# Renaming of the per-batch ordinal variables in the vector program of `last_layers`

A Trainium2 kernel in raw Bass, reviewed for correctness before it was run.

## The reference

~~~python
import numpy as np
import jax
import jax.numpy as jnp
def _softmax(x, axis=-1):
    return jax.nn.softmax(x, axis=axis)
def _gelu(x):
    return jax.nn.gelu(x, approximate=True)
def _silu(x):
    return jax.nn.silu(x)
def _sigmoid(x):
    return jax.nn.sigmoid(x)
def _layernorm(x, axis=-1, eps=1e-05):
    m = jnp.mean(x, axis=axis, keepdims=True)
    v = jnp.var(x, axis=axis, keepdims=True)
    return (x - m) / jnp.sqrt(v + eps)
def _scatter_add(tgt, idx, src, axis=0):
    return tgt.at[idx].add(src)
def _segment_sum(src, seg, n):
    return jax.ops.segment_sum(src, seg, n)
kernel_name = 'mk_adj_resnorm_d4_adj_r2_d67095'
def setup_inputs(seed: int=0):
    np.random.seed(seed)
    _w = jnp.asarray
    def _rec_inputs():
        import jax
        import jax.numpy as jnp
        _gk = jax.random.key(seed)
        x = 7.22e-05 + 1 * jax.random.normal(jax.random.fold_in(_gk, 1), (64, 128, 512), jnp.float32)
        _a = jax.random.bernoulli(jax.random.fold_in(_gk, 2), 0.03125, (128, 128))
        _a = jnp.logical_or(_a, jnp.swapaxes(_a, -1, -2))
        _a = jnp.logical_or(_a, jnp.eye(128, dtype=bool))
        _af = _a.astype(jnp.float32)
        _af = _af * jax.random.uniform(jax.random.fold_in(_gk, 3), (128, 128), jnp.float32, 0.05, 0.108252)
        adj = _af
        return (x, adj)
    x, adj = _rec_inputs()
    def _L0_gnn_setup():
        import jax, jax.numpy as jnp
        import numpy as np
        def _ada_gcn(xn, weight, bias):
            N, B, L = xn.shape
            x_norm = xn / jnp.maximum(jnp.linalg.norm(xn, axis=-1, keepdims=True), 1e-12)
            mean_sim = jnp.einsum('nbl,mbl->nm', x_norm, x_norm) / B
            k = max(int(N * 0.3), 1)
            _, idx = jax.lax.top_k(mean_sim, k + 1)
            rows = jnp.arange(N)[:, None]
            non_self = idx != rows
            order = jnp.cumsum(non_self.astype(jnp.int32), axis=1) - 1
            keep = non_self & (order < k)
            mask = jnp.zeros((N, N), dtype=bool).at[jnp.broadcast_to(rows, idx.shape), idx].set(keep)
            A = jnp.where(mask, mean_sim, jnp.zeros((), mean_sim.dtype))
            deg = A.sum(axis=0)
            dinv = jnp.where(deg > 0, jax.lax.rsqrt(deg), jnp.zeros((), deg.dtype))
            An = dinv[:, None] * A * dinv[None, :]
            xw = jnp.einsum('nbl,lo->nbo', xn, weight)
            out = jnp.einsum('sd,sbl->dbl', An, xw) + bias
            return out
        key = jax.random.key(seed)
        k1, k2 = jax.random.split(key)
        B, L, N = (32, 128, 512)
        x = jax.random.normal(k1, (B, L, N), dtype=jnp.float32)
        limit = float(np.sqrt(6.0 / (L + L)))
        weight = jax.random.uniform(k2, (L, L), dtype=jnp.float32, minval=-limit, maxval=limit)
        bias = jnp.zeros((L,), dtype=jnp.float32)
        return {'x': x, 'weight': weight, 'bias': bias}
    _L0_gnn_all = _L0_gnn_setup()
    _L0_gnn_in = {k: v for k, v in _L0_gnn_all.items() if k in ('bias',)}
    del _L0_gnn_all
    def _L1_gnn_setup():
        import jax, jax.numpy as jnp
        import numpy as np
        EPS = 1e-08
        def _row_stochastic_causal(A, causal_mask):
            A = A * causal_mask
            deg = jnp.maximum(A.sum(axis=-1, keepdims=True), EPS)
            return A / deg
        key = jax.random.key(seed)
        k = jax.random.split(key, 5)
        B, N, D = (4, 1024, 512)
        s = 1.0 / np.sqrt(D)
        h = jax.random.normal(k[0], (B, N, D), dtype=jnp.float32)
        W_lang = jax.random.normal(k[1], (D, D), dtype=jnp.float32) * s
        W_grav = jax.random.normal(k[2], (D, D), dtype=jnp.float32) * s
        W_V = jax.random.normal(k[3], (D, D), dtype=jnp.float32) * s
        W_O = jax.random.normal(k[4], (D, D), dtype=jnp.float32) * s
        causal_mask = jnp.tril(jnp.ones((N, N), dtype=jnp.float32))
        gate_logit = jnp.zeros((), jnp.float32)
        log_sigma = jnp.zeros((), jnp.float32)
        return {'h': h, 'causal_mask': causal_mask, 'W_lang': W_lang, 'W_grav': W_grav, 'W_V': W_V, 'W_O': W_O, 'gate_logit': gate_logit, 'log_sigma': log_sigma}
    _L1_gnn_all = _L1_gnn_setup()
    _L1_gnn_in = {k: v for k, v in _L1_gnn_all.items() if k in ('W_lang', 'W_grav', 'W_V', 'W_O', 'gate_logit', 'log_sigma')}
    del _L1_gnn_all
    def _L2_gnn_setup():
        import jax, jax.numpy as jnp
        import numpy as np
        def _ada_gcn(xn, weight, bias):
            N, B, L = xn.shape
            x_norm = xn / jnp.maximum(jnp.linalg.norm(xn, axis=-1, keepdims=True), 1e-12)
            mean_sim = jnp.einsum('nbl,mbl->nm', x_norm, x_norm) / B
            k = max(int(N * 0.3), 1)
            _, idx = jax.lax.top_k(mean_sim, k + 1)
            rows = jnp.arange(N)[:, None]
            non_self = idx != rows
            order = jnp.cumsum(non_self.astype(jnp.int32), axis=1) - 1
            keep = non_self & (order < k)
            mask = jnp.zeros((N, N), dtype=bool).at[jnp.broadcast_to(rows, idx.shape), idx].set(keep)
            A = jnp.where(mask, mean_sim, jnp.zeros((), mean_sim.dtype))
            deg = A.sum(axis=0)
            dinv = jnp.where(deg > 0, jax.lax.rsqrt(deg), jnp.zeros((), deg.dtype))
            An = dinv[:, None] * A * dinv[None, :]
            xw = jnp.einsum('nbl,lo->nbo', xn, weight)
            out = jnp.einsum('sd,sbl->dbl', An, xw) + bias
            return out
        key = jax.random.key(seed)
        k1, k2 = jax.random.split(key)
        B, L, N = (32, 128, 512)
        x = jax.random.normal(k1, (B, L, N), dtype=jnp.float32)
        limit = float(np.sqrt(6.0 / (L + L)))
        weight = jax.random.uniform(k2, (L, L), dtype=jnp.float32, minval=-limit, maxval=limit)
        bias = jnp.zeros((L,), dtype=jnp.float32)
        return {'x': x, 'weight': weight, 'bias': bias}
    _L2_gnn_all = _L2_gnn_setup()
    _L2_gnn_in = {k: v for k, v in _L2_gnn_all.items() if k in ('bias',)}
    del _L2_gnn_all
    def _L3_gnn_setup():
        import jax, jax.numpy as jnp
        import numpy as np
        DIM = 199
        K_HOP = 3
        def _khop_support(n, k):
            A = np.eye(n, dtype=np.float64)
            idx = np.arange(n)
            A[idx, (idx + 1) % n] = 1.0
            A[(idx + 1) % n, idx] = 1.0
            S = np.linalg.matrix_power(A, k)
            return (S > 0).astype(np.float32)
        key = jax.random.key(seed)
        kx, kk = jax.random.split(key)
        batch, n, f = (128, DIM, 512)
        x = jax.random.normal(kx, (batch, n, f), dtype=jnp.float32)
        support = jnp.asarray(_khop_support(n, K_HOP))
        limit = float(np.sqrt(6.0 / (n + n)))
        kernel = jax.random.uniform(kk, (n, n), minval=-limit, maxval=limit, dtype=jnp.float32)
        bias = jnp.zeros((f,), dtype=jnp.float32)
        return {'x': x, 'support': support, 'kernel': kernel, 'bias': bias}
    _L3_gnn_all = _L3_gnn_setup()
    _L3_gnn_in = {k: v for k, v in _L3_gnn_all.items() if k in ('bias',)}
    del _L3_gnn_all
    return {'x': x, 'adj': adj, 'L0_gnn_bias': _L0_gnn_in['bias'], 'L1_gnn_W_lang': _L1_gnn_in['W_lang'], 'L1_gnn_W_grav': _L1_gnn_in['W_grav'], 'L1_gnn_W_V': _L1_gnn_in['W_V'], 'L1_gnn_W_O': _L1_gnn_in['W_O'], 'L1_gnn_gate_logit': _L1_gnn_in['gate_logit'], 'L1_gnn_log_sigma': _L1_gnn_in['log_sigma'], 'L2_gnn_bias': _L2_gnn_in['bias'], 'L3_gnn_bias': _L3_gnn_in['bias']}
def reference(x, adj, L0_gnn_bias, L1_gnn_W_lang, L1_gnn_W_grav, L1_gnn_W_V, L1_gnn_W_O, L1_gnn_gate_logit, L1_gnn_log_sigma, L2_gnn_bias, L3_gnn_bias):
    import jax
    import jax.numpy as jnp
    def _L0_gnn_ref(x, weight, bias):
        import jax, jax.numpy as jnp
        import numpy as np
        def _ada_gcn(xn, weight, bias):
            N, B, L = xn.shape
            x_norm = xn / jnp.maximum(jnp.linalg.norm(xn, axis=-1, keepdims=True), 1e-12)
            mean_sim = jnp.einsum('nbl,mbl->nm', x_norm, x_norm) / B
            k = max(int(N * 0.3), 1)
            _, idx = jax.lax.top_k(mean_sim, k + 1)
            rows = jnp.arange(N)[:, None]
            non_self = idx != rows
            order = jnp.cumsum(non_self.astype(jnp.int32), axis=1) - 1
            keep = non_self & (order < k)
            mask = jnp.zeros((N, N), dtype=bool).at[jnp.broadcast_to(rows, idx.shape), idx].set(keep)
            A = jnp.where(mask, mean_sim, jnp.zeros((), mean_sim.dtype))
            deg = A.sum(axis=0)
            dinv = jnp.where(deg > 0, jax.lax.rsqrt(deg), jnp.zeros((), deg.dtype))
            An = dinv[:, None] * A * dinv[None, :]
            xw = jnp.einsum('nbl,lo->nbo', xn, weight)
            out = jnp.einsum('sd,sbl->dbl', An, xw) + bias
            return out
        xn = jnp.transpose(x, (2, 0, 1))
        num_levels = 1
        for _ in range(num_levels):
            xn = _ada_gcn(xn, weight, bias)
        return jnp.transpose(xn, (1, 2, 0))
    def _L1_gnn_ref(h, causal_mask, W_lang, W_grav, W_V, W_O, gate_logit, log_sigma):
        import jax, jax.numpy as jnp
        import numpy as np
        EPS = 1e-08
        def _row_stochastic_causal(A, causal_mask):
            A = A * causal_mask
            deg = jnp.maximum(A.sum(axis=-1, keepdims=True), EPS)
            return A / deg
        z_l = jnp.einsum('bnd,ed->bne', h, W_lang)
        z_g = jnp.einsum('bnd,ed->bne', h, W_grav)
        v = jnp.einsum('bnd,ed->bne', h, W_V)
        N = h.shape[-2]
        not_eye = 1.0 - jnp.eye(N, dtype=h.dtype)
        zn = z_l / jnp.maximum(jnp.linalg.norm(z_l, axis=-1, keepdims=True), EPS)
        A_l = jnp.maximum(jnp.einsum('bnd,bmd->bnm', zn, zn), 0.0) * not_eye
        sq = jnp.sum(z_g * z_g, axis=-1, keepdims=True)
        d2 = jnp.maximum(sq + jnp.swapaxes(sq, -1, -2) - 2.0 * jnp.einsum('bnd,bmd->bnm', z_g, z_g), 0.0)
        sigma = jnp.exp(log_sigma)
        A_g = jnp.exp(-d2 / (2.0 * sigma * sigma)) * not_eye
        K_l = _row_stochastic_causal(A_l, causal_mask)
        K_g = _row_stochastic_causal(A_g, causal_mask)
        w_l = jax.nn.sigmoid(gate_logit)
        K = w_l * K_l + (1.0 - w_l) * K_g
        out = jnp.einsum('bnm,bmd->bnd', K, v)
        return jnp.einsum('bnd,ed->bne', out, W_O)
    def _L2_gnn_ref(x, weight, bias):
        import jax, jax.numpy as jnp
        import numpy as np
        def _ada_gcn(xn, weight, bias):
            N, B, L = xn.shape
            x_norm = xn / jnp.maximum(jnp.linalg.norm(xn, axis=-1, keepdims=True), 1e-12)
            mean_sim = jnp.einsum('nbl,mbl->nm', x_norm, x_norm) / B
            k = max(int(N * 0.3), 1)
            _, idx = jax.lax.top_k(mean_sim, k + 1)
            rows = jnp.arange(N)[:, None]
            non_self = idx != rows
            order = jnp.cumsum(non_self.astype(jnp.int32), axis=1) - 1
            keep = non_self & (order < k)
            mask = jnp.zeros((N, N), dtype=bool).at[jnp.broadcast_to(rows, idx.shape), idx].set(keep)
            A = jnp.where(mask, mean_sim, jnp.zeros((), mean_sim.dtype))
            deg = A.sum(axis=0)
            dinv = jnp.where(deg > 0, jax.lax.rsqrt(deg), jnp.zeros((), deg.dtype))
            An = dinv[:, None] * A * dinv[None, :]
            xw = jnp.einsum('nbl,lo->nbo', xn, weight)
            out = jnp.einsum('sd,sbl->dbl', An, xw) + bias
            return out
        xn = jnp.transpose(x, (2, 0, 1))
        num_levels = 1
        for _ in range(num_levels):
            xn = _ada_gcn(xn, weight, bias)
        return jnp.transpose(xn, (1, 2, 0))
    def _L3_gnn_ref(x, support, kernel, bias):
        import jax, jax.numpy as jnp
        import numpy as np
        DIM = 199
        K_HOP = 3
        def _khop_support(n, k):
            A = np.eye(n, dtype=np.float64)
            idx = np.arange(n)
            A[idx, (idx + 1) % n] = 1.0
            A[(idx + 1) % n, idx] = 1.0
            S = np.linalg.matrix_power(A, k)
            return (S > 0).astype(np.float32)
        W = support * kernel
        out = jnp.einsum('bnf,nm->bmf', x, W)
        out = out + bias
        return out
    x = _layernorm(x + _L0_gnn_ref(x, adj, L0_gnn_bias), axis=-1)
    x = _layernorm(x + _L1_gnn_ref(x, adj, L1_gnn_W_lang, L1_gnn_W_grav, L1_gnn_W_V, L1_gnn_W_O, L1_gnn_gate_logit, L1_gnn_log_sigma), axis=-1)
    x = _layernorm(x + _L2_gnn_ref(x, adj, L2_gnn_bias), axis=-1)
    x = _layernorm(x + _L3_gnn_ref(x, adj, adj, L3_gnn_bias), axis=-1)
    return x
_drawn_inputs = setup_inputs
def setup_inputs(seed=0):
    import zlib
    import numpy as np
    out = dict(_drawn_inputs(seed))
    spreads = {'L0_gnn_bias': (0.0, 0.1), 'L2_gnn_bias': (0.0, 0.1), 'L3_gnn_bias': (0.0, 0.1)}
    factors = {}
    for name, (base, spread) in spreads.items():
        noise = np.random.default_rng([zlib.crc32(name.encode()), seed]).standard_normal(out[name].shape)
        drawn = base * np.exp(spread * noise) if base else spread * noise
        out[name] = jnp.asarray(drawn.astype(out[name].dtype))
    for name, factor in factors.items():
        out[name] = (out[name] * factor).astype(out[name].dtype)
    return out
~~~

## The kernel before

This version passed the check below.

Parts that the change does not touch are left out, as marked.

~~~python
from contextlib import ExitStack
from itertools import count
import numpy as np
import concourse.bass as bass
from concourse import mybir
F32 = mybir.dt.float32
F32R = mybir.dt.float32r
ALU = mybir.AluOpType
ACT = mybir.ActivationFunctionType
AX = mybir.AxisListType
P = 128
N = 512
CH = N // P
GRP = 4
SGRP = 8
TOP = max(int(N * 0.3), 1)
LN_EPS = 1e-5
NORM_EPS = 1e-12
EPS = 1e-8
NEVER = -2.0 ** 126
CHOSEN = -2.0 ** 127
TRI = [0, 512, 896, 1152]
TRI_W = 1280
SERIAL = count()
# ... lines 25 to 28 left out
def scope(nc, ctx):
    own = lambda name: f"{name}_{next(SERIAL)}"
    sb = lambda name, shape, dt=F32: ctx.enter_context(nc.sbuf_tensor(own(name), shape, dt))
    ps = lambda name, shape=(P, 512): ctx.enter_context(nc.psum_tensor(own(name), list(shape), F32))
    taken = []
    def sem(name):
        taken.append(nc.alloc_semaphore(own(name)))
# ... lines 36 to 558 left out
HILO = [(0, 0), (0, 1), (1, 0)]
def gnn_layer_pair(nc, s, x, out, u_l, u_g, wov, n2):
    nb = x.shape[0]
    groups = nb // GRP
    with ExitStack() as ctx:
# ... lines 564 to 589 left out
        xw_made, xw_hi_ok, xw_lo_ok, l0_made = (sem(n) for n in ("xw_made", "xw_hi_ok", "xw_lo_ok", "l0_made"))
        ya_ok, st_a_ok, rs_a_ok, xa_ok, xb_ok = (
            sem(n) for n in ("ya_ok", "st_a_ok", "rs_a_ok", "xa_ok", "xb_ok"))
        ht_made, ht_hi_ok, ht_lo_ok = (sem(n) for n in ("ht_made", "ht_hi_ok", "ht_lo_ok"))
        y_made, y_hi_ok, y_lo_ok = (sem(n) for n in ("y_made", "y_hi_ok", "y_lo_ok"))
# ... lines 595 to 599 left out
        kt_made, kt_hi_ok, kt_lo_ok, l1_made = (sem(n) for n in ("kt_made", "kt_hi_ok", "kt_lo_ok", "l1_made"))
        yb_ok, st_b_ok, rs_b_ok, xo_ok, sq_ok = (
            sem(n) for n in ("yb_ok", "st_b_ok", "rs_b_ok", "xo_ok", "sq_ok"))
        sq_hi_ok, sq_lo_ok = sem("sq_hi_ok"), sem("sq_lo_ok")
        cf_ok, sg_ok = sem("cf_ok"), sem("sg_ok")
# ... lines 605 to 616 left out
        def _(sp):
# ... lines 618 to 621 left out
            def turn(gp, ga):
                for kind, i in (("store", 0), ("store", 1), ("load", 0), ("store", 2), ("store", 3),
                                ("load", 1), ("load", 2), ("load", 3)):
                    if kind == "load" and ga is not None:
                        at = sp.snap(GRP * (ga + 1) + i)
                        sp.wait_ge(ya_ok, GRP * ga + i + 1)
                        load(at, i)
                    elif kind == "store" and gp is not None:
# ... lines 630 to 648 left out
        def _(pe):
            def turn(gp, g, ga):
                def hturn(i):
# ... lines 652 to 654 left out
                    elif i == 1:
                        pe.wait_ge(ya_ok, GRP * (ga + 1))
                    else:
                        pe.wait_ge(ht_lo_ok, GRP * ga + i - 1)
# ... lines 659 to 670 left out
                def l0(i):
                    pe.wait_ge(xw_hi_ok, GRP * ga + i + 1)
                    pe.wait_ge(xw_lo_ok, 1 + GRP * ga + i + 1)
                    if not first(ga) or i:
                        pe.wait_ge(ya_ok, GRP * ga + i)
                    if i == 0 and not first(ga):
                        pe.wait_ge(ht_lo_ok, GRP * ga)
# ... lines 678 to 699 left out
                def mprod(c):
                    pe.wait_ge(y_hi_ok, 8 * g + 2 * (c + 1))
                    pe.wait_ge(y_lo_ok, 8 * g + 2 * (c + 1))
                    if c == 0:
                        pe.wait_ge(yb_ok, GRP * (g + 1))
                    for i in range(GRP):
                        for n, (a, b) in enumerate(HILO):
# ... lines 707 to 745 left out
                def l1(i):
# ... lines 747 to 749 left out
                    if i >= 2:
                        pe.wait_ge(yb_ok, GRP + GRP * gp + i - 1)
                    for n, (a, b) in enumerate(HILO):
                        mm = nc.tensor.matmul(mp[i % 2][:], kt[a][:, i, :], v[b][:, i, :], start=(n == 0), stop=(n == 2))
# ... lines 754 to 762 left out
                A, B, C = ga is not None, g is not None, gp is not None
# ... lines 764 to 825 left out
        def _(act):
            copy = lambda o, i: nc.scalar.activation(o, i, ACT.Copy)
            def turn(gp, g, ga):
# ... lines 829 to 873 left out
                A, B, C = ga is not None, g is not None, gp is not None
# ... lines 875 to 938 left out
        def _(pool):
            def turn(gp, g, ga):
                def keep(i):
                    if g is None:
                        return
                    pool.wait_ge(xa_ok, GRP * g + i + 1)
                    pool.wait_ge(yb_ok, GRP * g + i + 1)
                    own_step(pool, passed)
                    nc.gpsimd.tensor_copy(xb[:, i, :], xa[:, i, :]).then_inc(xb_ok, 1)
# ... lines 948 to 980 left out
        def _(dve):
            def lo_part(lo, full, hi, done):
                nc.vector.tensor_tensor(lo, full, hi.bitcast(F32), ALU.subtract).then_inc(done, 1)
            def turn(gp, g, ga):
# ... lines 985 to 990 left out
                def residual_a(i):
# ... lines 992 to 994 left out
                    nc.vector.scalar_tensor_tensor(out=ya[:, i % 2, :], in0=l0_ps[:], scalar=s.b0[:, 0:1],
                                                   in1=xin[:, i, :], op0=ALU.add, op1=ALU.add).then_inc(ya_ok, 1)
                def stats_a(i):
                    j = slice(i % 2, i % 2 + 1)
                    statistics(nc, dve, ya[:, i % 2, :], st_a[:, i % 2, :], mv_a[:, i % 2, :], ve_a[:, j], nm_a[:, j],
                               ya_ok, st_a_ok, GRP * ga + i + 1, passed)
                def y_lo(c):
                    for k in range(2):
# ... lines 1003 to 1081 left out
                def residual_b(i):
                    dve.wait_ge(l1_made, GRP * gp + i + 1)
                    dve.wait_ge(xb_ok, GRP + GRP * gp + i + 1)
                    dve.wait_ge(stored[i], 16 * (gp + 1))
                    nc.vector.tensor_tensor(xo[:, i, :], mp[i % 2][:], xb[:, i, :], ALU.add).then_inc(yb_ok, 1)
                def stats_b(i):
                    dve.wait_ge(yb_ok, GRP + GRP * gp + i + 1)
                    j = slice(i, i + 1)
                    statistics(nc, dve, xo[:, i, :], st_b[:, i, :], mv_b[:, i, :], ve_b[:, j], nm_b[:, j],
                               yb_ok, st_b_ok, GRP * gp + i + 1, passed)
                A, B, C = ga is not None, g is not None, gp is not None
                if A:
# ... lines 1094 to 1124 left out
                if B:
                    y_lo(2)
                if A:
                    residual_a(2)
                    stats_a(2)
                    xw_lo_(3)
                if B:
                    y_lo(3)
                if A:
                    residual_a(3)
                    stats_a(3)
                if B:
                    v_lo(0)
                    diagonals()
                    v_lo(1)
                    diag_r()
                    metric_l()
                    distances()
                if A:
                    ht_lo(0)
                if B:
                    v_lo(2)
                    kernel_l()
                if A:
                    ht_lo(1)
                if B:
                    kernel_g()
                    v_lo(3)
                if A:
                    ht_lo(2)
                    ht_lo(3)
            dve.sem_inc(xw_lo_ok, 1)
            dve.sem_inc(v_lo_ok, GRP)
            dve.sem_inc(kt_lo_ok, 1)
            dve.sem_inc(yb_ok, GRP)
            turns(dve, turn)
def last_layers(nc, s, x, xw, out):
    nb = x.shape[0]
    groups = nb // GRP
    with ExitStack() as ctx:
        sb, ps, sem = scope(nc, ctx)
        xin = sb("xin", [P, GRP, N])
        xw_hi, xw_lo = sb("xw_hi", [P, 2, N], F32R), sb("xw_lo", [P, 2, N], F32R)
        xa = sb("xa", [P, GRP, N])
        x_hi, x_lo = sb("x_hi", [P, GRP, N], F32R), sb("x_lo", [P, GRP, N], F32R)
        xo = sb("xo", [P, GRP, N])
        st, mv = sb("st", [P, GRP, 2, 6]), sb("mv", [P, GRP, 2, 2])
        ve, nm, rs, nbias = (sb(n, [P, GRP, 2]) for n in ("ve", "nm", "rs", "nbias"))
        l2_ps, l3_ps = [ps("l2_ps0"), ps("l2_ps1")], [ps("l3_ps0"), ps("l3_ps1")]
        x_loaded = [sem(f"x_in{i}") for i in range(GRP)]
        stored = [sem(f"stored{i}") for i in range(GRP)]
        passed = sem("passed")
        xw_hi_ok, xw_lo_ok, l2_made, l3_made = (sem(n) for n in ("xw_hi_ok", "xw_lo_ok", "l2_made", "l3_made"))
        ya_ok, yb_ok, bn_a_ok, bn_b_ok, agg_ok, st_ok, rs_ok = (
            sem(n) for n in ("ya_ok", "yb_ok", "bn_a_ok", "bn_b_ok", "agg_ok", "st_ok", "rs_ok"))
        xa_ok, x_hi_ok, x_lo_ok, xo_ok = (sem(n) for n in ("xa_ok", "x_hi_ok", "x_lo_ok", "xo_ok"))
        block = ctx.enter_context(nc.Block())
        def turns(eng, turn):
            turn(None, None, 0, True)
            turn(None, 0, 1, True)
            with eng.Fori(0, groups - 3) as gp:
                turn(gp, gp + 1, gp + 2, True)
            turn(groups - 3, groups - 2, groups - 1, False)
            turn(groups - 2, groups - 1, None, False)
        def of_batch(ga, i):
            return xw[:, bass.ds(GRP * ga + i, 1), :].rearrange("p a n -> p (a n)")
        def of_step(g, ga, i):
            b = (g, i) if g is not None else None
            a = ((ga, i - 1) if ga is not None else None) if i else ((g, GRP - 1) if g is not None else None)
            kinds = slice(0 if a else 1, 2 if b else 1)
            return b, a, kinds, (GRP * ga if ga is not None else GRP * groups) + i + 1
        def step_before(gp, g, ga, i):
            if i:
                return (*of_step(g, ga, i - 1), i - 1)
            return (*of_step(gp, g, GRP - 1), GRP - 1) if g is not None else (None, None, None, 0, 0)
        def after(ga, i, more):
            if ga is None or (i + 1 == GRP and not more):
                return None
            return (ga, i + 1) if i + 1 < GRP else (ga + 1, 0)
        @block.sync
        def _(sp):
            def load(b, i):
                sp.dma_start(xin[:, i, :], x[bass.ds(b, 1)].rearrange("a p n -> p (a n)")).then_inc(x_loaded[i], 16)
            def store(b, i):
                sp.dma_start(out[bass.ds(b, 1)].rearrange("a p n -> p (a n)"), xo[:, i, :]).then_inc(stored[i], 16)
            for i in range(GRP):
                load(i, i)
            for i in range(GRP):
                sp.wait_ge(ya_ok, i + 1)
                load(GRP + i, i)
            with sp.Fori(0, groups - 2) as g:
                for i in range(GRP):
                    at = sp.snap(g * GRP + i)
                    sp.wait_ge(xo_ok, GRP * g + i + 1)
                    store(at, i)
                    at = sp.snap(g * GRP + 2 * GRP + i)
                    sp.wait_ge(ya_ok, GRP * g + GRP + i + 1)
                    load(at, i)
            for g in (groups - 2, groups - 1):
                for i in range(GRP):
                    sp.wait_ge(xo_ok, GRP * g + i + 1)
                    store(g * GRP + i, i)
            for i in range(GRP):
                sp.wait_ge(stored[i], 16 * (groups + 1))
        @block.tensor
        def _(pe):
            def turn(gp, g, ga, more):
                def l2(i):
                    pe.wait_ge(xw_hi_ok, GRP * ga + i + 1)
                    pe.wait_ge(xw_lo_ok, GRP * ga + i + 1)
                    if not first(ga) or i >= 2:
                        pe.wait_ge(ya_ok, GRP * ga + i - 1)
                    xwp, anp = (xw_hi, xw_lo), (s.an_hi, s.an_lo)
                    for c in range(CH):
                        for n, (a, b) in enumerate(HILO):
                            mm = nc.tensor.matmul(l2_ps[i % 2][:], xwp[a][:, i % 2, c * P:(c + 1) * P], anp[b][:, c, :],
                                                  start=(c == 0 and n == 0), stop=(c == CH - 1 and n == 2))
                    mm.then_inc(l2_made, 1)
                def l3(i):
                    pe.wait_ge(x_hi_ok, GRP * g + i + 1)
                    pe.wait_ge(x_lo_ok, GRP * g + i + 1)
                    pe.wait_ge(yb_ok, GRP * g + i + 1)
                    wp, xp = (s.res_w_hi, s.res_w_lo), (x_hi, x_lo)
                    for n, (a, b) in enumerate(HILO):
                        mm = nc.tensor.matmul(l3_ps[i % 2][:], wp[a][:], xp[b][:, i, :], start=(n == 0), stop=(n == 2))
                    mm.then_inc(l3_made, 1)
                for i in range(GRP):
                    if g is not None:
                        l3(i)
                    if ga is not None:
                        l2(i)
            turns(pe, turn)
        @block.scalar
        def _(act):
            def xw_hi_(ga, i):
                act.wait_ge(l2_made, GRP * ga + i + 1)
                nc.scalar.activation(xw_hi[:, i % 2, :], of_batch(ga, i), ACT.Copy).then_inc(xw_hi_ok, 1)
            def turn(gp, g, ga, more):
                for i in range(GRP):
                    following = after(ga, i, more)
                    if following:
                        xw_hi_(*following)
                    normalise(*step_before(gp, g, ga, i))
            def normalise(b, a, kinds, step, slot):
                if a or b:
                    act.wait_ge(rs_ok, 2 * step - 2)
                if b:
                    nc.scalar.activation(xo[:, slot, :], xo[:, slot, :], ACT.Identity,
                                         scale=rs[:, slot, 1:2], bias=nbias[:, slot, 1:2]).then_inc(xo_ok, 1)
                if a:
                    n = GRP * a[0] + a[1] + 1
                    nc.scalar.activation(xa[:, a[1], :], xa[:, a[1], :], ACT.Identity,
                                         scale=rs[:, slot, 0:1], bias=nbias[:, slot, 0:1]).then_inc(xa_ok, 1)
                    act.wait_ge(xa_ok, n)
                    act.wait_ge(l3_made, n)
                    nc.scalar.activation(x_hi[:, a[1], :], xa[:, a[1], :], ACT.Copy).then_inc(x_hi_ok, 1)
            act.sem_inc(l2_made, 2)
            act.sem_inc(l3_made, GRP)
            for i in range(GRP):
                act.sem_inc(stored[i], 16)
            xw_hi_(0, 0)
            turns(act, turn)
            normalise(*of_step(groups - 1, None, GRP - 1), GRP - 1)
        @block.gpsimd
        def _(pool):
            def xw_lo_(ga, i):
                pool.wait_ge(xw_hi_ok, GRP * ga + i + 1)
                nc.gpsimd.tensor_tensor(xw_lo[:, i % 2, :], of_batch(ga, i), xw_hi[:, i % 2, :].bitcast(F32),
                                        ALU.subtract).then_inc(xw_lo_ok, 1)
            def turn(gp, g, ga, more):
                for i in range(GRP):
                    following = after(ga, i, more)
                    if following:
                        xw_lo_(*following)
                    b, a, kinds, step = of_step(g, ga, i)
                    if a or b:
                        w = kinds.stop - kinds.start
                        pool.wait_ge(st_ok, step - 1)
                        nc.gpsimd.tensor_tensor(rs[:, i, kinds], ve[:, i, kinds], s.neghalf[:, 0:w],
                                                ALU.pow).then_inc(rs_ok, 1)
                        pool.wait_ge(rs_ok, 2 * step - 3)
                        nc.gpsimd.tensor_tensor(nbias[:, i, kinds], nm[:, i, kinds], rs[:, i, kinds],
                                                ALU.mult).then_inc(rs_ok, 1)
                    low_part(step_before(gp, g, ga, i)[1])
            def low_part(a):
                if a:
                    n = GRP * a[0] + a[1] + 1
                    pool.wait_ge(x_hi_ok, n)
                    nc.gpsimd.tensor_tensor(x_lo[:, a[1], :], xa[:, a[1], :], x_hi[:, a[1], :].bitcast(F32),
                                            ALU.subtract).then_inc(x_lo_ok, 1)
            xw_lo_(0, 0)
            turns(pool, turn)
        @block.vector
        def _(dve):
            def turn(gp, g, ga, more):
                for i in range(GRP):
                    b, a, kinds, step = of_step(g, ga, i)
                    if not (a or b):
                        continue
                    if b:
                        nb_ = GRP * g + i + 1
                        dve.wait_ge(l3_made, GRP + nb_)
                        dve.wait_ge(stored[i], 16 * (g + 1))
                        nc.vector.tensor_tensor(xo[:, i, :], l3_ps[i % 2][:], s.b3[:], ALU.add).then_inc(yb_ok, 1)
                    if a:
                        na = GRP * a[0] + a[1] + 1
                        dve.wait_ge(l2_made, 2 + na)
                        dve.wait_ge(x_loaded[a[1]], 16 * (a[0] + 1))
                        nc.vector.scalar_tensor_tensor(out=xa[:, a[1], :], in0=l2_ps[a[1] % 2][:],
                                                       scalar=s.b2[:, 0:1], in1=xin[:, a[1], :],
                                                       op0=ALU.add, op1=ALU.add).then_inc(ya_ok, 1)
                    if b:
                        dve.wait_ge(yb_ok, 2 + nb_)
                        nc.vector.bn_stats(st[:, i, 1, :], xo[:, i, :]).then_inc(bn_b_ok, 1)
                    if a:
                        dve.wait_ge(ya_ok, na)
                        nc.vector.bn_stats(st[:, i, 0, :], xa[:, a[1], :]).then_inc(bn_a_ok, 1)
                    if b:
                        dve.wait_ge(bn_b_ok, nb_)
                        own_step(dve, passed)
                        agg = nc.vector.bn_aggr(mv[:, i, 1, :], st[:, i, 1, :])
                    if a:
                        dve.wait_ge(bn_a_ok, na)
                        own_step(dve, passed)
                        agg = nc.vector.bn_aggr(mv[:, i, 0, :], st[:, i, 0, :])
                    agg.then_inc(agg_ok, 1)
                    dve.wait_ge(agg_ok, step - 1)
                    nc.vector.tensor_scalar(ve[:, i, kinds], mv[:, i, kinds, 1], LN_EPS, None, ALU.add)
                    nc.vector.tensor_scalar(nm[:, i, kinds], mv[:, i, kinds, 0], -1.0, None, ALU.mult).then_inc(st_ok, 1)
            dve.sem_inc(yb_ok, 2)
            turns(dve, turn)
def adj_resnorm_kernel(nc, x, adj, bias0, w_lang, w_grav, w_v, w_o, gate, log_sigma, bias2, bias3, out):
    nb = x.shape[0]
    assert x.shape[1:] == (P, N) and nb % SGRP == 0 and nb <= P
    between = nc.dram_tensor("between", [nb, P, N], F32, kind="Internal").ap()
    n2 = nc.dram_tensor("n2", [nb, N], F32, kind="Internal").ap()
    spill_hi = nc.dram_tensor("spill_hi", [nb, N], F32, kind="Internal").ap()
    spill_lo = nc.dram_tensor("spill_lo", [nb, N], F32, kind="Internal").ap()
    s = Shared()
    s.nb = nb
    with ExitStack() as ctx:
        constants(nc, ctx, s)
        def similarities(xres, source, psum_room):
            with ExitStack() as row_room:
                sb, _, _ = scope(nc, row_room)
                rows = sb("rows", [2 * SGRP, nb // SGRP, N], F32R)
                if source is None:
                    first_norms(nc, s, x, xres, n2, (adj, bias0, bias2, bias3, gate, log_sigma))
                _, ps, _ = scope(nc, psum_room)
                hh, hl = [ps(f"hh{k}") for k in range(3)], [ps(f"hl{k}") for k in range(CH)]
                norm_rows(nc, s, n2, rows, spill_hi, spill_lo)
                similarity(nc, s, xres, rows, hh, hl, source)
            return hh, hl
        def adjacency(hh, hl, psum_room, weights, xres):
            with ExitStack() as choice_room:
                sb, _, _ = scope(nc, choice_room)
                sim, work = sb("sim", [P, CH, N]), sb("work", [P, CH, 8 + N])
                whole_similarity(nc, s, hh, hl, sim, work)
                psum_room.close()
                choose(nc, s, work, weights, xres)
                normal_adjacency(nc, s, sim, work)
        with ExitStack() as psum_room, ExitStack() as weight_room:
            with ExitStack() as x_room:
                sb, _, _ = scope(nc, x_room)
                hh, hl = similarities(sb("xres", [P, nb, N]), None, psum_room)
            sb, _, _ = scope(nc, weight_room)
            dst = {k: [sb(f"u_{k}_{p}", [P, TRI_W], F32R) for p in ("hi", "lo")] for k in ("lang", "grav")}
            dst["ov"] = [sb(f"wov_{p}", [P, CH, N], F32R) for p in ("hi", "lo")]
            adjacency(hh, hl, psum_room, ({"lang": w_lang, "grav": w_grav, "v": w_v, "o": w_o}, dst), None)
            gnn_layer_pair(nc, s, x, between, dst["lang"], dst["grav"], dst["ov"], n2)
        with ExitStack() as psum_room, ExitStack() as x_room:
            sb, _, _ = scope(nc, x_room)
            xres = sb("xres", [P, nb, N])
            hh, hl = similarities(xres, between, psum_room)
            adjacency(hh, hl, psum_room, None, xres)
            last_layers(nc, s, between, xres, out)
_INS = ["x", "adj", "L0_gnn_bias", "L1_gnn_W_lang", "L1_gnn_W_grav", "L1_gnn_W_V", "L1_gnn_W_O",
        "L1_gnn_gate_logit", "L1_gnn_log_sigma", "L2_gnn_bias", "L3_gnn_bias"]
def kernel(**inputs):
    import concourse.bacc as _bacc
    from concourse.bass_utils import run_bass_kernel_spmd as _run
    nc = _bacc.Bacc("TRN2", target_bir_lowering=False, num_devices=1)
    arrays, args = {}, []
    for name in _INS:
        a = np.ascontiguousarray(inputs[name])
        if a.ndim == 0:
            a = a.reshape(1, 1)
        arrays[f"in_{name}"] = a
        args.append(nc.dram_tensor(f"in_{name}", a.shape, mybir.dt.from_np(a.dtype), kind="ExternalInput").ap())
    shape = inputs["x"].shape
    out = nc.dram_tensor("out_0", shape, F32, kind="ExternalOutput").ap()
    adj_resnorm_kernel(nc, *args, out)
    r = _run(nc, [arrays], core_ids=[0])
    return r.results[0]["out_0"]
~~~

## The change

The change gives the two running batch numbers in the vector engine's turn of `last_layers` clearer names. The ordinal of the batch in its fourth layer becomes `n_b`, which keeps it apart from the batch count `nb`. The ordinal of the batch in its third layer becomes `n_a` to match. The instructions, waits and increments are meant to stay as they were.

~~~diff
--- before.py
+++ after.py
@@ -1321,31 +1321,31 @@
                     b, a, kinds, step = of_step(g, ga, i)
                     if not (a or b):
                         continue
                     if b:
-                        nb_ = GRP * g + i + 1
-                        dve.wait_ge(l3_made, GRP + nb_)
+                        n_b = GRP * g + i + 1
+                        dve.wait_ge(l3_made, GRP + n_b)
                         dve.wait_ge(stored[i], 16 * (g + 1))
                         nc.vector.tensor_tensor(xo[:, i, :], l3_ps[i % 2][:], s.b3[:], ALU.add).then_inc(yb_ok, 1)
                     if a:
-                        na = GRP * a[0] + a[1] + 1
-                        dve.wait_ge(l2_made, 2 + na)
+                        n_a = GRP * a[0] + a[1] + 1
+                        dve.wait_ge(l2_made, 2 + n_a)
                         dve.wait_ge(x_loaded[a[1]], 16 * (a[0] + 1))
                         nc.vector.scalar_tensor_tensor(out=xa[:, a[1], :], in0=l2_ps[a[1] % 2][:],
                                                        scalar=s.b2[:, 0:1], in1=xin[:, a[1], :],
                                                        op0=ALU.add, op1=ALU.add).then_inc(ya_ok, 1)
                     if b:
-                        dve.wait_ge(yb_ok, 2 + nb_)
+                        dve.wait_ge(yb_ok, 2 + n_b)
                         nc.vector.bn_stats(st[:, i, 1, :], xo[:, i, :]).then_inc(bn_b_ok, 1)
                     if a:
-                        dve.wait_ge(ya_ok, na)
+                        dve.wait_ge(ya_ok, n_a)
                         nc.vector.bn_stats(st[:, i, 0, :], xa[:, a[1], :]).then_inc(bn_a_ok, 1)
                     if b:
-                        dve.wait_ge(bn_b_ok, nb_)
+                        dve.wait_ge(bn_b_ok, n_b)
                         own_step(dve, passed)
                         agg = nc.vector.bn_aggr(mv[:, i, 1, :], st[:, i, 1, :])
                     if a:
-                        dve.wait_ge(bn_a_ok, na)
+                        dve.wait_ge(bn_a_ok, n_a)
                         own_step(dve, passed)
                         agg = nc.vector.bn_aggr(mv[:, i, 0, :], st[:, i, 0, :])
                     agg.then_inc(agg_ok, 1)
                     dve.wait_ge(agg_ok, step - 1)
~~~

## The check

The check is the build for the chip, then a run in the instruction-level simulator with its race detector on. The run must end, and the outputs must be finite and agree with the reference within bounds. The ways it can end:

A. it passes
B. a data race: two accesses to the same memory (SBUF, PSUM or DRAM) that nothing orders, a PSUM bank conflict among them
C. a semaphore race: a wait that different increments can meet, or an increment or clear that is not ordered with a wait and can change what the wait sees
D. deadlock or hang: instructions wait on each other for ever, whether the build finds the cycle, the simulator stops, or the run times out
E. NaN or inf turns up in an output or on the way
F. wrong values: finite, but they differ from the reference by more than the check allows
G. a read of memory that was never written or still holds another tile's data, or an access out of bounds
H. the build refuses the kernel: no space, an operand or instruction that the hardware rules do not allow, or a check of the builder such as low-precision accumulation
I. the chip stops the program with an error

## The review, before the run

The diff touches one function, the vector engine's `turn` inside `last_layers`. It replaces `nb_` by `n_b` and `na` by `n_a`. The first question is whether every use moved; the second is whether a new name captures something else.

**Completeness.** `nb_` was read in three waits: `l3_made`, `yb_ok` and `bn_b_ok`. All three now read `n_b`. `na` was read in the waits on `l2_made`, `ya_ok` and `bn_a_ok`, and all three now read `n_a`. The lines after the hunk use only `step`, `kinds`, `i` and the buffers. No old name remains to raise a NameError during the build.

**Binding.** `n_b` is assigned under the first `if b:` and read only there and under later `if b:` branches of the same trip. `n_a` follows `if a:` in the same way. Neither branch can read a value left from an earlier trip.

**Shadowing.** `last_layers` is shown whole and no other `n_a` or `n_b` appears in it. Assigning them makes them local to `turn`. The outer `nb`, which sets `groups = nb // GRP`, is not assigned here and stays the batch count. `normalise` and `low_part` have their own local `n`. The expressions `GRP * g + i + 1` and `GRP * a[0] + a[1] + 1` are unchanged, so values built from the `Fori` index are built the same way.

**Counts, with 64 batches and 16 groups.**
- `l3_made` starts at 4 through `act.sem_inc(l3_made, GRP)`. Batch number n raises it to 4 + n, and the wait is `GRP + n_b`. It matches.
- `l2_made` starts at 2, and the wait is `2 + n_a`. It matches.
- `yb_ok` starts at 2 through `dve.sem_inc(yb_ok, 2)`, and the wait before `bn_stats` is `2 + n_b`, the value this batch's add produces.
- `ya_ok`, `bn_a_ok` and `bn_b_ok` start at zero and are raised once per batch. The waits are the exact ordinals.
- `agg_ok` rises once per step that is not skipped. The first step is 2 (`i` is 1, `a` is `(0, 0)`) and waits for 1. The last is 68 and waits for 67. It matches.
- `stored[i]` starts at 16, so group 0 passes `16 * (g + 1)` at once. Group g then waits for the store of group g − 1.
- `x_loaded` reaches `16 * (a[0] + 1)` when the load of that group lands.

**Buffers and banks.**
- `l3_ps[i % 2]` is rewritten after `pe.wait_ge(yb_ok, GRP * g + i + 1)`. With the preset of 2, that means the batch two earlier has been read out.
- `l2_ps[i % 2]` is guarded by `ya_ok >= GRP * ga + i - 1`, again two batches earlier.
- `xw_hi` is reused after `l2_made` covers two batches earlier. `xw_lo` follows it through `xw_hi_ok`.
- `xin` is reloaded only after `ya_ok` covers its reader.
- Each `xo` slot waits on its store.

**Same-engine reads after writes.** The Trainium skill's page "VectorE: DVE Perf Modes" says the engine's drain does not make these safe without a semaphore. The waits that provide it, on `yb_ok`, `ya_ok`, `bn_b_ok` and `bn_a_ok`, are all among the renamed lines and keep their thresholds. The wait on `agg_ok` is untouched.

**Shapes, dtypes, numerics, space.** No operand, allocation or instruction changes. The emitted program should be the one that already passed.

The place that deserves the least trust is the set of six waits that read the new names, because a missed or swapped name there would loosen an ordering. Each has been matched to its producer: the `b` waits use `n_b`, the `a` waits use `n_a`.

Chances: A 97%, B 0.5%, C 0.4%, D 0.5%, E 0.2%, F 0.4%, G 0.2%, H 0.7%, I 0.1%.

Forecast: A

## The result

The version passed the check.

## Why

The change alters which Python names hold two values (integers, or expressions of the loop index inside the `Fori`) while the builder runs. The instructions in the changed lines, their operands and their increments are the same. The question was whether all six waits still get their old thresholds, and they do: three read `n_b`, three read `n_a`, and both assignments keep their expressions. The pass agrees with that reading.

**Binding.** `n_b` is set under `if b:` and read only there and under later `if b:` branches of the same trip. `n_a` is treated alike under `if a:`. An old name left in a read would have raised a NameError while the kernel was built. A name read under the wrong condition could have been unbound, for instance `n_b` in the first turn, where `b` is None.

**The two numbers differ by three.** Where both exist and `i` is at least 1, `b` is `(g, i)` and `a` is `(g + 1, i - 1)`, so `n_b = 4g + i + 1` and `n_a = 4g + i + 4`. With `i` at 0, `a` is `(g, 3)`, and the difference is again three. What a swap would do depends on the direction and on the branch.

- `n_b` in an `a` wait would stop the build in the first turn, where `a` exists, `b` is None and `n_b` is unbound. If it were bound, the threshold would be three lower: `dve.wait_ge(bn_a_ok, n_b)` would already be met and would no longer order `bn_stats` before `bn_aggr`.
- `n_a` in the wait on `l3_made` would also stop the build, because in the second turn it is read before it is assigned. In the two later `b` waits it is bound and raises the threshold by three. `dve.wait_ge(yb_ok, 2 + n_a)` asks for `5 + n_b`. Only the vector engine raises `yb_ok`, and at that point it has reached `2 + n_b`, so the wait is never met.

Both cases are not run.

**The neighbouring name `nb`.** `dve.wait_ge(l3_made, GRP + nb)` would ask for 68, the final count with 64 batches. The tensor engine waits on `yb_ok` before each `l3`, and past the preset of 2 the vector engine raises it only after this wait, so after two `l3` neither would go on. This is not run. The real lines use `n_b`.

**Reuse of `xa`.** The wait `dve.wait_ge(l3_made, GRP + n_b)` does more than guard `l3_ps`. After the preset of `GRP`, it means that `l3` of batch `n_b` has finished, and `l3` itself waited on `x_hi_ok` and `x_lo_ok` for that batch. The slot of `xa` written next in the same trip belonged to batch `n_b - 1` where `i` is at least 1, and likewise at `i` 0. The scalar and pool readers of that batch have finished by then. The wait `dve.wait_ge(l2_made, 2 + n_a)` gives the same order, because the tensor engine issues that `l2` after `l3` of batch `n_b - 1`.

**PSUM banks.** `l3` rewrites a bank after `yb_ok` covers the batch two earlier, and `l2` does the same through `ya_ok`. The increments on those semaphores did not change.

**Not settled.** The bodies of `first` and `own_step` are left out, as are parts of the pair layer. That they are sound rests on the earlier pass and this one, not on lines that can be read here.

## On a chip

The pass shows the order that the simulator models; it does not show how the chip times these engines, and no chip run is shown. When both batches are present, `agg.then_inc(agg_ok, 1)` falls only on the second `bn_aggr`, so the first one's result is ordered before its reader by program order and by the wait on the second `bn_aggr`, which runs between. The Trainium skill's page "VectorE: DVE Perf Modes" reports that one intervening instruction removed the stale reads it measured, but not for this pair of instructions.

## The review in hindsight

The forecast was right. The deciding step was to list each old name's three reads, find the new name in all of them, and then match each threshold to its producer with the presets of 4 and 2 counted in. Checking that neither name is read outside its own branch closed another way for the build to fail.

Two places are weaker. The buffer list omits `xa`, whose slot is rewritten in every trip that has an `a`. Its order against the scalar and pool readers runs through two of the renamed waits, those on `l3_made` and `l2_made`, so they carried more than the review credits them with.

The review also says that "a missed or swapped name there would loosen an ordering". A missed name would stop the build, as its own paragraph on completeness says. `n_b` in an `a` wait would stop it too, since `n_b` is unbound in the first turn; `n_a` in the `b` wait on `yb_ok` or `bn_b_ok` asks for three more than is reached, and the engine would hang. Following the branches of the first two turns and subtracting the two expressions would have shown this.

## What to carry to other kernels

In a rename inside code that computes semaphore thresholds, list every read of each old name, and check that the new one is bound on every path that reads it. Where two ordinals run side by side, work out their difference: it helps to tell whether a swap that still builds would loosen a wait or make it unreachable. Then ask what else each renamed wait orders, since one wait may protect a buffer that its own line does not name.
